# A change to a kernel

A Trainium2 kernel in raw Bass. Each change is traced through the code before it is run; then its result is given, and at the end why.

## The inputs

From the reference program:

~~~python
kernel_name = 'mk_hybrid_d1_jaxref_r8_58bbe9'
~~~

The reference program's inputs, by name, type and shape:

~~~text
L0_attn_a_x: float32 [16, 256, 128]
L0_attn_a_wq: float32 [16, 64, 128]
L0_attn_a_wk: float32 [16, 64, 128]
L0_attn_a_wv: float32 [16, 64, 128]
L0_attn_a_wo: float32 [128, 1024]
L0_attn_b_Wq: float32 [128, 128]
L0_attn_b_Wk: float32 [128, 128]
L0_attn_b_Wv: float32 [128, 128]
L0_attn_b_Wo: float32 [128, 128]
L0_attn_b_bo: float32 [128]
L0_ffn_slot_init: float32 [64, 128]
L0_ffn_w1: float32 [256, 64]
L0_ffn_b1: float32 [64]
L0_ffn_w2: float32 [64, 64]
L0_ffn_b2: float32 [64]
L0_ffn_tau: float32 [1]
L0_ffn_Wih: float32 [384, 128]
L0_ffn_Whh: float32 [384, 128]
L0_ffn_bih: float32 [384]
L0_ffn_bhh: float32 [384]
L0_ffn_wq: float32 [128, 32]
L0_ffn_bq: float32 [32]
L0_ffn_wk: float32 [128, 32]
L0_ffn_bk: float32 [32]
L0_ffn_wv: float32 [128, 128]
L0_ffn_bv: float32 [128]
L0_ffn_ln_g: float32 [128]
L0_ffn_ln_b: float32 [128]
L0_ffn_wvp: float32 [128, 128]
L0_ffn_bvp: float32 [128]
L0_ffn_wo: float32 [128, 128]
L0_ffn_bo: float32 [128]
~~~

## The kernel

This version passes the check below. Parts that the changes do not touch are left out, as marked.

~~~python
import concourse.bass as bass
from concourse import mybir
from contextlib import ExitStack
import numpy as np
F32 = mybir.dt.float32
F16 = mybir.dt.float16
BF16 = mybir.dt.bfloat16
ACT = mybir.ActivationFunctionType
ALU = mybir.AluOpType
X_AXIS = mybir.AxisListType.X
NB, SEQ, D = 16, 256, 128
NT = NB * SEQ // 128
QT = SEQ // 128
H = 16
EA = 64
EB = D // H
GA = H // 4
NS, TOPK, DQ, DH = 64, 8, D // 4, D // 2
EPS = 1e-5
V_UP = 32.0
CHUNKS = 2
CB = NB // CHUNKS
CT = CB * QT
PAIRS = CB // 2
MASKED = -1e30
TAKEN = -3e38
W = EA + 1
ROLLS = H // 2
class Chain:
    def __init__(self, eng, sem):
        self.eng, self.sem, self.count, self.looped = eng, sem, 0, 0
    def link(self, ins):
        self.count += 1
        ins.then_inc(self.sem, 1)
        self.eng.wait_ge(self.sem, self.looped + self.count)
    def enter(self, trip, per):
        self.looped, self.before, self.per = trip * per, self.count, per
    def leave(self, trips):
        assert self.count - self.before == self.per, (self.count - self.before, self.per)
        self.looped, self.count = 0, self.before + trips * self.per
# ... lines 41 to 45 left out
        def put(cond, *new):
            steps.extend((kind, g, n) for kind, n in new if cond)
# ... lines 48 to 59 left out
        put(prepare, ("vlo", 0))
        put(g == 0 and not last, ("norm", 0))
        put(g == 2 and not last, ("renew", 0))
        put(prepare, ("masks", 1))
        put(True, ("later", 1))
        put(prepare, ("max", 1))
        put(True, ("exps", 1), ("exph", 1))
        put(g == 1 and not last, ("xt", 0))
        put(g == 1 and not first, ("project", 0))
        put(last and g == 2, ("ffn_stats", 0), ("ffn_rstd", 0))
        put(last and g == 3, ("set", 0), ("ffn_apply", 0))
    return steps
def b_steps(par, former=True, before=True, third=True, ahead=True, ahead2=True, tail=False):
    one, two = ahead, ahead2
    steps = []
    def put(cond, *names):
        if cond:
            steps.extend((n[0], par, n[1]) if isinstance(n, tuple) else (n, par, 0) for n in names)
    put(two, "norm")
    put(True, "soft")
    put(third, "project")
    put(one, "klow")
    put(True, "shift")
    put(third, "finish")
    put(one, "early")
    put(third, "add")
    put(two, "apply")
    put(former, ("gather", 1))
    put(True, ("weigh", 0))
    put(former, "normal")
    put(True, ("weigh", 1))
    put(one, ("roll", 0), ("roll", 1), "v", "values", ("roll", 2))
    put(before, "yt")
    put(one, ("roll", 3), ("roll", 4))
    put(True, "sumexp")
    put(tail, ("ffn_stats", 0), ("ffn_rstd", 0))
    put(one, ("roll", 5), ("dots", 0))
    put(two, "xt")
    put(one, ("roll", 6))
    put(two, "xlow")
    put(one, ("roll", 7), ("dots", 1), ("flip", 0))
    put(True, ("gather", 0))
    put(one, ("flip", 1))
    put(two, "qk")
    return steps
A_PROLOGUE = [("norm", 3, 0), ("apply", 3, 0), ("xt", 3, 0), ("renew", 3, 0), ("qk", 3, 0), ("qk", 3, 1), ("lo", 3, 0),
              ("lo", 3, 1), ("masks", 3, 0), ("max", 3, 0), ("v", 3, 0), ("vlo", 3, 0), ("masks", 3, 1), ("max", 3, 1)]
A_EPILOGUE = [("normal", 0, 0), ("turn", 0, 0), ("pv", 0, 0), ("pv", 0, 1), ("normal", 1, 0), ("set", 1, 1), ("turn", 1, 0),
              ("ffn_stats", 1, 1), ("ffn_rstd", 1, 1), ("project", 1, 0)]
B_PROLOGUE = [("norm", 0, 0), ("apply", 0, 0), ("xt", 0, 0), ("xlow", 0, 0), ("qk", 0, 0), ("klow", 1, 0), ("early", 1, 0),
              ("v", 1, 0), ("values", 1, 0)]
for m in range(ROLLS):
    B_PROLOGUE += [("roll", 1, m)] + ([("dots", 1, m // 4)] if m % 4 == 3 else [])
B_PROLOGUE += [("flip", 1, 0), ("flip", 1, 1), ("norm", 1, 0), ("apply", 1, 0), ("xt", 1, 0), ("xlow", 1, 0), ("qk", 1, 0)]
B_EPILOGUE = [("project", 0, 0), ("finish", 0, 0), ("add", 0, 0), ("yt", 0, 0), ("gather", 0, 1), ("normal", 0, 0),
              ("ffn_apply", 0, 0), ("ffn_stats", 0, 1), ("ffn_rstd", 0, 1), ("project", 1, 0), ("finish", 1, 0),
              ("add", 1, 0), ("ffn_apply", 0, 1), ("hidden", 0, 0), ("yt", 1, 0),
              ("project", 2, 0), ("finish", 2, 0), ("add", 2, 0)]
R_STEPS = ("qk", "v", "turn", "project", "xt", "yt")
def fills_of(steps):
    return [s for s in steps if s[0] in R_STEPS]
A_PLAN = [(A_PROLOGUE, -1, None), (a_steps(first=True), 0, None), (a_steps(), 1, NB - 2),
          (a_steps(last=True), NB - 1, None), (A_EPILOGUE, NB, None)]
B_PLAN = [(B_PROLOGUE, -1, None),
          (b_steps(0, former=False, before=False, third=False) + b_steps(1, before=False, third=False), 0, None),
          (b_steps(0, third=False) + b_steps(1), 1, None),
          (b_steps(0) + b_steps(1), 2, NB // 2 - 3),
          (b_steps(0, ahead2=False) + b_steps(1, ahead=False, ahead2=False, tail=True), NB // 2 - 1, None),
          (B_EPILOGUE, NB // 2, None)]
F_PLAN = [("stats", 2), ("hidden", 0), ("apply", 1), ("apply", 2), ("logits", 0), ("hidden", 1), ("logits", 1),
          ("topa", 0), ("topb", 0), ("topa", 1), ("expo", 0), ("expo", 1), ("alpha", 0), ("read", 0), ("topb", 1), ("slots", 0),
          ("inputs", 0), ("wih", 0), ("alpha", 1), ("gates", 0), ("candidate", 0), ("read", 1), ("new", 0), ("slots", 1),
          ("qkv", 0), ("inputs", 1), ("scores", 0), ("wih", 1), ("gates", 1), ("probs", 0), ("candidate", 1), ("attend", 0),
          ("new", 1), ("qkv", 1), ("values", 0), ("scores", 1), ("out", 0), ("probs", 1), ("attend", 1), ("add", 0),
          ("values", 1), ("out", 1), ("add", 1)]
EARLY = [(), (("hidden", 0), ("apply", 1))]
PIECES = [(0, CT), (CT, CT - 4), (NT - 4, 4)]
class Fill:
    def __init__(self, number, looped, former):
        self.bank, self.count, self.former = number % 2, number + 1 + looped, former
def run_plan(eng, plan, do, chain=None, per=0):
    number, history = 0, []
    for steps, index, trips in plan:
        mine = fills_of(steps)
        if trips:
            assert len(mine) % 2 == 0 and [f[0] for f in history[-2:]] == mine[-2:]
            with eng.Fori(0, trips) as i:
                if chain:
                    chain.enter(i, per)
                past, k = [(f, index - 1 + i) for f in mine[-2:]], 0
                for step in steps:
                    fill = None
                    if step[0] in R_STEPS:
                        fill = Fill(number + k, i * len(mine), past[-2])
                        past.append((step, index + i))
                        k += 1
                    do(step, index + i, fill)
            if chain:
                chain.leave(trips)
            history += [(f, index + trips - 1) for f in mine]
            number += trips * len(mine)
        else:
            for step in steps:
                fill = None
                if step[0] in R_STEPS:
                    fill = Fill(number, 0, history[-2] if len(history) >= 2 else None)
                    history.append((step, index))
                    number += 1
                do(step, index, fill)
PACK_NAMES = {
# ... lines 170 to 176 left out
def build(nc, x_in, w_in, shapes, scratch, out):
    ctx = ExitStack()
    with ctx:
        def sb(name, shape, dt=F32, stage=ctx):
            return stage.enter_context(nc.sbuf_tensor(name, shape, dt))
        def sem(name):
            return ctx.enter_context(nc.semaphore(name))
# ... lines 184 to 200 left out
        b_w_h, b_w_l = sb("b_w_h", [128, 3, 128], F16), sb("b_w_l", [128, 3, 128], F16)
        w2s = sb("w2s", [NS + 1, NS])
        inv_tau = sb("inv_tau", [NS + 1, 2])
        slot_mean, c1 = sb("slot_mean", [128, 1]), sb("c1", [DH, 1])
        brz = sb("brz", [128, 2])
        gate_h, hn_half = sb("gate_h", [128, 2, NS]), sb("hn_half", [128, NS])
        cmid_rows, wcomb, crow = sb("cmid_rows", [128, 128]), sb("wcomb", [128, 128]), sb("crow", [128, 128])
        wsum = sb("wsum", [128, 128])
        minus_half, eps = sb("minus_half", [128, CT]), sb("eps", [128, CT])
        X = sb("X", [128, NT, D])
        stats, mv = sb("stats", [128, 2 + NT, 6]), sb("mv", [128, 2 + NT, 2])
        veps, rstd = sb("veps", [128, 2 + NT]), sb("rstd", [128, 2 + NT])
        zeros, minus_m, shift = sb("zeros", [128, QT]), sb("minus_m", [128, QT]), sb("shift", [128, QT])
        xn = sb("xn", [128, QT, D])
        gate = sb("gate", [128, 1])
        xhl, a_xhl = sb("xhl", [128, 2, SEQ], F16), sb("a_xhl", [128, 2, SEQ], F16)
        xh, xl = xhl[:, 0, :], xhl[:, 1, :]
        a_vh, a_vl = sb("a_vh", [128, GA, QT, 4, W], F16), sb("a_vl", [128, GA, QT, 4, EA], F16)
        f_h = sb("f_h", [DH + 1, CT * 128])
        f_xs = [sb(f"f_xs{c}", [128, CT, D + 1]) for c in range(CHUNKS)]
        f_p = [sb(f"f_p{c}", [128, PAIRS, 2 * NS]) for c in range(CHUNKS)]
        with ExitStack() as in_f:
            f_xt = sb("f_xt", [128, CT * 128], stage=in_f)
            f_v8 = sb("f_v8", [128, CT, TOPK], stage=in_f)
            f_z = sb("f_z", [128, CT, NS], stage=in_f)
            f_sum = sb("f_sum", [128, CT], stage=in_f)
            CHUNK_BUFFERS = {
# ... lines 228 to 259 left out
        banks = ctx.enter_context(nc.psum_tensor("PS", [128, 8, 512], F32))
        PS = [banks[:, i, :] for i in range(8)]
        R, T, M, O = PS[0:2], PS[2:4], PS[4:6], PS[6:8]
        ROLLED, DOTS = PS[2:5], PS[5]
        TT, MM, OO = banks[:, 2:4, :], banks[:, 4:6, :], banks[:, 6:8, :]
# ... lines 265 to 270 left out
        def mm3(pe, dst, ah, al, bh, bl, start, stop):
            pe.matmul(dst, ah, bh, start=start, stop=False, skip_group_check=True)
            pe.matmul(dst, ah, bl, start=False, stop=False, skip_group_check=True)
            return pe.matmul(dst, al, bh, start=False, stop=stop, skip_group_check=True)
        def wait(eng, semaphore, value):
            if not (isinstance(value, int) and value <= 0):
                eng.wait_ge(semaphore, value)
        def one_tile(t):
            return slice(t, t + 1) if isinstance(t, int) else bass.ds(t, 1)
        def norm_stats(dve, link, X, tile, n, o=0):
            for t in range(n):
                ins = dve.bn_stats(stats[:, o + t, :], X[:, one_tile(tile + t), :].rearrange("p a d -> p (a d)"))
            link(ins)
            dve.memset(gate[:, :], 0.0)
            for t in range(n):
                ins = dve.bn_aggr(mv[:, o + t, :], stats[:, o + t, :])
            return ins
        def norm_rstd(pool, link, n, o=0):
            link(pool.tensor_tensor(veps[:, o:o + n], mv[:, o:o + n, 1], eps[:, 0:n], ALU.add))
            return pool.tensor_tensor(rstd[:, o:o + n], veps[:, o:o + n], minus_half[:, 0:n], ALU.pow)
        def norm_apply(dve, X, tile, n, dst, o=0):
            for t in range(n):
                ins = dve.tensor_scalar(dst[:, t, 0:D], X[:, one_tile(tile + t), :].rearrange("p a d -> p (a d)"),
                                        mv[:, o + t, 0:1], rstd[:, o + t:o + t + 1], ALU.subtract, ALU.mult)
            return ins
# ... lines 296 to 300 left out
        def norm_piece(dve, link, kind, rep, piece):
            tile, n = PIECES[piece]
            k = len(PIECES) * rep + piece + 1
            if kind == "ffn_stats":
                norm_stats(dve, link, X, tile, n, 2 + tile).then_inc(f["stats"], 1)
            else:
                dve.wait_ge(f["rstd"], k)
                first = tile % CT
                norm_apply(dve, X, tile, n, f_xs[tile // CT][:, first:first + n, :], 2 + tile).then_inc(f["normed"], 1)
        def rstd_piece(pool, link, rep, piece):
            tile, n = PIECES[piece]
            pool.wait_ge(f["stats"], len(PIECES) * rep + piece + 1)
            norm_rstd(pool, link, n, 2 + tile).then_inc(f["rstd"], 1)
        a_filled = sem("a_filled")
        a_stats, a_rstd, a_normed = sem("a_stats"), sem("a_rstd"), sem("a_normed")
# ... lines 316 to 320 left out
        def a_read(step, b):
            kind, g, j = step
            u = GA * b + g
            return {"qk": (a_lo, 2 * (u + 1) + j + 1), "v": (a_values, u + 2),
                    "turn": (a_turned, u - 1), "project": (a_added, b), "xt": (a_xl, b + 2)}[kind]
        def half(par):
            return slice(64 * par, 64 * par + 64)
        def causal(pe, banks, width, at, z):
            for part in range(2):
                for par in range(2):
                    dst = banks[par][:, 0:2 * width].rearrange("p (h c) -> p h c", h=2)
                    pe.matmul(dst[:, :, at + 64 * part:at + 64 * part + 64], w["pick"][half(par), 2 * z + part, :],
                              w["tri"][half(par), z:z + 1, :].to_broadcast([64, 2, 64]), start=part == 0, stop=False,
                              skip_group_check=True)
        def a_tensor(pe):
            def do(step, b, fill):
                kind, g, j = step
                u = GA * b + g
                me, nx = g % 2, (g + 1) % 2
                if fill:
                    dst = R[fill.bank]
                    if fill.former:
                        wait(pe, *a_read(*fill.former))
                if kind == "set":
                    if j == 0:
                        pe.wait_ge(a_maxed, 2 * GA * NB)
                    set_tensor(pe, j)
                elif kind == "xt":
# ... lines 349 to 406 left out
                elif kind == "pv":
                    q = j
                    if q == 0:
                        pe.wait_ge(a_values, u)
                        wait(pe, a_normal, u - 1)
                    pe.wait_ge(a_split, 2 * u + q - 1)
                    for h in range(4):
# ... lines 414 to 443 left out
        def a_scalar(act):
            def do(step, b, fill):
                kind, g, j = step
                u = GA * b + g
                me, nx = g % 2, (g + 1) % 2
                if kind in ("xt", "qk", "v", "turn"):
                    act.wait_ge(a_filled, fill.count)
                    src = R[fill.bank]
                if kind == "xt":
                    act.activation(a_xhl[:, 0, :], src[:, 0:SEQ], ACT.Copy).then_inc(a_xh, 1)
                elif kind == "renew":
                    act.wait_ge(a_xl, b + 2)
                    act.activation(xhl[:, :, :], a_xhl[:, :, :], ACT.Copy).then_inc(a_renewed, 1)
                elif kind == "qk":
                    act.activation(a_qk_h[:, nx, j, :, :].rearrange("p z t -> p (z t)"), src[:, :],
                                   ACT.Copy).then_inc(a_hi, 1)
                elif kind == "v":
                    act.activation(a_vh[:, (g + 1) % GA, :, :, 0:EA], src[:, :].rearrange("p (t h e) -> p t h e", t=QT, h=4),
                                   ACT.Copy).then_inc(a_vhi, 1)
                elif kind == "exps":
                    act.wait_ge(a_exp_mm, 2 * u + j + 1)
                    act.activation((a_p0, a_p1)[j][:, me, :, :, :].rearrange("p a h q -> p a (h q)"),
                                   TT[:, :, 0:512 - 256 * j], ACT.Exp, scale=EA ** -0.5)
                elif kind == "exph":
                    act.activation((a_ph0, a_ph1)[j][:, me, :, :, :].rearrange("p a h q -> p a (h q)"),
                                   TT[:, :, 0:512 - 256 * j], ACT.Exp, scale=EA ** -0.5).then_inc(a_exped, 1)
                elif kind == "turn":
                    c = 2 * ((g - 2) % GA)
                    act.activation(a_ot[:, c:c + 2, :], src[:, :].rearrange("p (c t) -> p c t", c=2),
                                   ACT.Copy).then_inc(a_turned, 1)
            run_plan(act, A_PLAN, do)
        def a_vector(dve, chain):
            link, split = chain.link, {}
            def do(step, b, fill):
                kind, g, j = step
                u = GA * b + g
                me, nx = g % 2, (g + 1) % 2
                if kind in ("ffn_stats", "ffn_apply"):
                    if j == 1:
                        dve.wait_ge(a_added, NB - 2)
                    norm_piece(dve, link, kind, 0, j)
                elif kind == "set":
                    set_vector(dve, link, j)
                elif kind == "norm":
                    if isinstance(b, int) and b == 0:
                        dve.wait_ge(x_early, 16)
                    elif not isinstance(b, int) or b > 0:
                        dve.wait_ge(x_late, 16)
                    norm_stats(dve, link, X, (b + 1) * QT, QT).then_inc(a_stats, 1)
                elif kind == "apply":
                    dve.wait_ge(a_rstd, b + 2)
                    norm_apply(dve, X, (b + 1) * QT, QT, xn).then_inc(a_normed, 1)
                elif kind == "xt":
                    dve.wait_ge(a_xh, b + 2)
                    dve.tensor_tensor(a_xhl[:, 1, :], R[fill.bank][:, 0:SEQ], a_xhl[:, 0, :],
                                      ALU.subtract).then_inc(a_xl, 1)
                elif kind == "qk":
                    split[j] = fill.bank
                elif kind == "lo":
                    dve.wait_ge(a_hi, 2 * (u + 1) + j + 1)
                    dve.tensor_tensor(a_qk_l[:, nx, j, :, :].rearrange("p z t -> p (z t)"), R[split[j]][:, :],
                                      a_qk_h[:, nx, j, :, :].rearrange("p z t -> p (z t)"),
                                      ALU.subtract).then_inc(a_lo, 1)
                elif kind == "v":
                    split[2] = fill.bank
                elif kind == "vlo":
                    dve.wait_ge(a_vhi, u + 2)
                    dve.tensor_tensor(a_vl[:, (g + 1) % GA, :, :, :], R[split[2]][:, :].rearrange("p (t h e) -> p t h e", t=QT, h=4),
                                      a_vh[:, (g + 1) % GA, :, :, 0:EA], ALU.subtract).then_inc(a_values, 1)
                elif kind == "max":
                    dve.wait_ge(a_max_mm, 2 * (u + 1) + j + 1)
                    dve.tensor_reduce(a_nm[:, nx, j, :].rearrange("p (a h) -> p a h", a=2)[:, :, 0:2],
                                      MM[:, :, 0:256 * (j + 1)].rearrange("p a (h k) -> p a h k", h=2),
                                      X_AXIS, ALU.max, negate=True).then_inc(a_maxed, 1)
                elif kind == "maxrow":
                    dve.wait_ge(a_row_mm, u + 1)
                    dve.tensor_copy(a_nmt[:, me, :], a_row[:, 0:SEQ]).then_inc(a_maxrow, 1)
                elif kind == "normal":
                    dve.wait_ge(a_pv, 2 * (u - 1))
                    o = OO[:, :, 0:4 * W].rearrange("p q (h e) -> p q h e", h=4)
                    link(dve.reciprocal(a_rs[:, :, :], o[:, :, :, EA:EA + 1].rearrange("p q h a -> p q (h a)")))
                    dve.tensor_tensor(a_o[:, me, :, :, :], o[:, :, :, 0:EA],
                                      a_rs[:, :, :].unsqueeze(3).to_broadcast([128, QT, 4, EA]),
                                      ALU.mult).then_inc(a_normal, 1)
                elif kind == "project":
                    dve.wait_ge(a_filled, fill.count)
                    xb = X[:, bass.ds((b - 1) * QT, QT), :]
                    dve.tensor_tensor(xb, R[fill.bank][:, 0:SEQ].rearrange("p (t d) -> p t d", t=QT), xb,
                                      ALU.add).then_inc(a_added, 1)
            run_plan(dve, A_PLAN, do, chain, 1 + GA)
            dve.wait_ge(a_added, NB)
        def a_gpsimd(pool, chain):
            def do(step, b, fill):
                kind, g, j = step
                u = GA * b + g
                if kind == "ffn_rstd":
                    rstd_piece(pool, chain.link, 0, j)
                elif kind == "norm":
                    pool.wait_ge(a_stats, b + 2)
                    norm_rstd(pool, chain.link, QT).then_inc(a_rstd, 1)
                elif kind == "exph":
                    pool.wait_ge(a_exped, 2 * u + j + 1)
                    p, ph, pl = ((a_p0, a_ph0, a_pl0), (a_p1, a_ph1, a_pl1))[j]
                    pool.tensor_tensor(*(n[:, g % 2, :, :, :].rearrange("p a h q -> p (a h q)") for n in (pl, p, ph)),
                                       ALU.subtract).then_inc(a_split, 1)
            run_plan(pool, A_PLAN, do, chain, 1)
        b_filled = sem("b_filled")
        b_stats, b_rstd, b_normed = sem("b_stats"), sem("b_rstd"), sem("b_normed")
        b_xres, b_kres = sem("b_xres"), sem("b_kres")
        b_xh, b_xl, b_hi, b_lo, b_values = sem("b_xh"), sem("b_xl"), sem("b_hi"), sem("b_lo"), sem("b_values")
        b_rolled, b_multiplied, b_dotted = sem("b_rolled"), sem("b_multiplied"), sem("b_dotted")
        b_maxed, b_shifted, b_exped, b_weighed, b_normal = sem("b_maxed"), sem("b_shifted"), sem("b_exped"), sem("b_weighed"), sem("b_normal")
        b_raised, b_flipped = sem("b_raised"), sem("b_flipped")
        b_gathered, b_summed, b_divided = sem("b_gathered"), sem("b_summed"), sem("b_divided")
        b_stored, b_loaded, b_turned, b_added = sem("b_stored"), sem("b_loaded"), sem("b_turned"), sem("b_added")
        def rolled_values(par, t, h0, n):
            v = b_v[:, par, t, 0:1, h0:h0 + 1]
            return bass.AP(v.tensor, v.offset, [list(v.ap[0]), [1, n], [2 * H, EB], [1, H]])
        def rolled_exps(par, t, h0, n):
            x = b_e[:, par, t, h0:h0 + 1, 0:1]
            return bass.AP(x.tensor, x.offset, [list(x.ap[0]), [H, n], [0, EB], [1, H]])
        def b_read(step, i):
            kind, par, j = step
            b = 2 * i + par
            return {"qk": (b_lo, b + 3), "v": (b_values, b + 2), "yt": (b_turned, b - 1), "project": (b_added, b - 2),
                    "xt": (b_xl, b + 3)}[kind]
        def b_tensor(pe):
            low = [None, None, None]
            def do(step, i, fill):
                kind, par, j = step
                b = 2 * i + par
                nx = 1 - par
                if fill:
                    dst = R[fill.bank]
                    if fill.former:
                        wait(pe, *b_read(*fill.former))
                if kind == "xt":
                    pe.wait_ge(b_normed, b + 3)
# ... lines 582 to 612 left out
                elif kind == "early" or kind == "roll" and j > 0:
                    m = ROLLS * (b + 1) + j
                    if j == 0:
                        pe.wait_ge(b_lo, b + 2)
                    wait(pe, b_multiplied, m - 1 if j < 2 else m - 2)
                    for e in range(2):
                        pe.matmul(ROLLED[j % 3][:, e * SEQ:(e + 1) * SEQ], w["roll"][:, 2 * j + e, :], b_kh[:, nx, :],
# ... lines 620 to 623 left out
                elif kind == "dots":
                    pe.wait_ge(b_multiplied, ROLLS * (b + 1) + 4 * j + 4)
                    wait(pe, b_raised, 2 * (b + 1) + j)
                    for e in range(2):
                        for n in range(4):
# ... lines 629 to 631 left out
                elif kind == "flip":
                    pe.wait_ge(b_raised, 2 * (b + 1) + j + 1)
                    if j == 0:
                        wait(pe, b_exped, b)
                    for t in range(QT):
                        ins = pe.matmul(O[nx][:, t * 256 + 128 * j:t * 256 + 128 * j + 128], b_st[:, j, t * 128:(t + 1) * 128],
# ... lines 638 to 665 left out
        def b_scalar(act):
            bank, low, fresh = [None], [None, None], [None]
            def do(step, i, fill):
                kind, par, j = step
                b = 2 * i + par
                if kind in ("xt", "qk", "yt"):
                    act.wait_ge(b_filled, fill.count)
                    src = R[fill.bank]
                if kind == "xt":
                    low[0] = src[:, 0:SEQ]
                    act.activation(xh[:, :], src[:, 0:SEQ], ACT.Copy).then_inc(b_xh, 1)
                elif kind == "xlow":
                    act.wait_ge(b_xres, b + 3)
                    act.activation(xl[:, :], low[0], ACT.Copy).then_inc(b_xl, 1)
                elif kind == "qk":
                    low[1] = src[:, SEQ:2 * SEQ]
                    act.activation(b_qt[:, par, :], src[:, 0:SEQ], ACT.Copy)
                    act.activation(b_kh[:, par, :], src[:, SEQ:2 * SEQ], ACT.Copy).then_inc(b_hi, 1)
                elif kind == "klow":
                    act.wait_ge(b_kres, b + 2)
                    act.activation(b_kl[:, 1 - par, :], low[1], ACT.Copy).then_inc(b_lo, 1)
                elif kind == "apply":
                    act.wait_ge(b_rstd, b + 3)
                    for t in range(QT):
                        ins = act.activation(xn[:, t, :], X[:, one_tile((b + 2) * QT + t), :].rearrange("p a d -> p (a d)"),
                                             ACT.Identity, scale=rstd[:, t:t + 1], bias=shift[:, t:t + 1])
                    ins.then_inc(b_normed, 1)
                elif kind == "v":
                    fresh[0] = R[fill.bank], fill.count
                elif kind == "values":
                    made, count = fresh[0]
                    act.wait_ge(b_filled, count)
                    wait(act, b_weighed, 2 * b)
                    for n in range(2):
                        ins = act.activation(b_v[:, 1 - par, :, :, n * H:(n + 1) * H],
                                             made[:, 0:SEQ].rearrange("p (t h e) -> p t e h", t=QT, h=H), ACT.Copy)
                    ins.then_inc(b_values, 1)
                elif kind == "dots":
                    act.wait_ge(b_dotted, 2 * (b + 1) + j + 1)
                    act.activation(b_st[:, j, :], DOTS[:, j * SEQ:(j + 1) * SEQ], ACT.Copy).then_inc(b_raised, 1)
                elif kind == "shift":
                    act.wait_ge(b_shifted, b + 1)
                    act.activation(b_e[:, par, :, :, :], O[par][:, :].rearrange("p (t s h) -> p t h s", t=QT, s=H),
                                   ACT.Exp, scale=EB ** -0.5).then_inc(b_exped, 1)
                elif kind == "project":
                    bank[0] = R[fill.bank], fill.count
                elif kind == "add":
                    projected, count = bank[0]
                    act.wait_ge(b_filled, count)
                    act.activation(X[:, bass.ds((b - 3) * QT, QT), :], projected[:, 0:SEQ]
                                   .rearrange("p (t d) -> p t d", t=QT), ACT.Copy).then_inc(b_added, 1)
                elif kind == "hidden":
                    hidden_scalar(act, 0, CHUNKS + 1)
                elif kind == "yt":
                    act.activation(b_yt[:, :], src[:, 0:SEQ], ACT.Copy).then_inc(b_turned, 1)
            run_plan(act, B_PLAN, do)
        def b_vector(dve, chain):
            link = chain.link
            def do(step, i, fill):
                kind, par, j = step
                b = 2 * i + par
                if kind in ("ffn_stats", "ffn_apply"):
                    if kind == "ffn_stats":
                        dve.wait_ge(b_added, (NB // 2, NB - 2)[j])
                    norm_piece(dve, link, kind, 1, j)
                elif kind == "norm":
                    wait(dve, b_rstd, b + 2)
                    norm_stats(dve, link, X, (b + 2) * QT, QT).then_inc(b_stats, 1)
                elif kind == "roll":
                    dve.wait_ge(b_rolled, ROLLS * (b + 1) + j + 1)
                    if j == 0:
                        dve.wait_ge(b_lo, b + 2)
                    if j % 4 == 0:
                        wait(dve, b_dotted, 2 * b + j // 4 + 1)
                    dve.tensor_tensor(b_prod[:, j, :, :], ROLLED[j % 3][:, :].rearrange("p (e t) -> p e t", e=2),
                                      b_qt[:, 1 - par, :].unsqueeze(1).to_broadcast([128, 2, SEQ]),
                                      ALU.mult).then_inc(b_multiplied, 1)
                elif kind == "soft":
                    dve.wait_ge(b_flipped, 2 * (b + 1))
                    sc = O[par][:, :].rearrange("p (t s h) -> p t h s", t=QT, s=H)
                    dve.tensor_reduce(b_nm[:, :, :], sc, X_AXIS, ALU.max, negate=True).then_inc(b_maxed, 1)
                elif kind == "sumexp":
                    dve.wait_ge(b_exped, b + 1)
                    link(dve.tensor_reduce(b_rs[:, par, :, :], b_e[:, par, :, :, :],
                                           X_AXIS, ALU.add))
                    dve.reciprocal(b_rs[:, par, :, :].rearrange("p t h -> p (t h)"),
                                   b_rs[:, par, :, :].rearrange("p t h -> p (t h)")).then_inc(b_divided, 1)
                elif kind == "gather":
                    dve.wait_ge(b_weighed, 2 * b if j else 2 * b + 1)
                    ins = dve.tensor_reduce(b_s[:, par ^ j, j, :], b_w8[:, j, :, :, :].rearrange("p h e s -> p (h e) s"),
                                            X_AXIS, ALU.add)
                    ins.then_inc((b_gathered, b_summed)[j], 1)
            run_plan(dve, B_PLAN, do, chain, 2 * 2)
            dve.wait_ge(b_added, NB)
        def b_gpsimd(pool, chain):
            def do(step, i, fill):
                kind, par, j = step
                b = 2 * i + par
                if kind == "ffn_rstd":
                    rstd_piece(pool, chain.link, 1, j)
                elif kind == "norm":
                    pool.wait_ge(b_stats, b + 3)
                    wait(pool, b_normed, b + 2)
                    pool.tensor_tensor(minus_m[:, :], zeros[:, :], mv[:, 0:QT, 0], ALU.subtract)
                    chain.link(norm_rstd(pool, chain.link, QT))
                    pool.tensor_tensor(shift[:, :], minus_m[:, :], rstd[:, 0:QT], ALU.mult).then_inc(b_rstd, 1)
                elif kind == "normal":
                    pool.wait_ge(b_summed, b)
                    pool.wait_ge(b_divided, b)
                    wait(pool, b_stored, 32 * (b - 1))
                    pool.tensor_tensor(b_o[:, :, :, :].rearrange("p t h e -> p (t h) e"),
                                       b_s[:, 1 - par, :, :].rearrange("p t (h e) -> p (t h) e", e=EB),
                                       b_rs[:, 1 - par, :, :].rearrange("p t h -> p (t h)").unsqueeze(2)
                                       .to_broadcast([128, QT * H, EB]), ALU.mult).then_inc(b_normal, 1)
                elif kind == "weigh":
                    if j == 0:
                        pool.wait_ge(b_exped, b + 1)
                        pool.wait_ge(b_values, b + 1)
                        wait(pool, b_gathered, b)
                    else:
                        wait(pool, b_summed, b)
                    pool.tensor_tensor(b_w8[:, j, :, :, :], rolled_values(par, j, 0, H), rolled_exps(par, j, 0, H),
                                       ALU.mult).then_inc(b_weighed, 1)
            run_plan(pool, B_PLAN, do, chain, 2 * 2)
        GROUPS = CT // 4
        def f_order(t):
            b, q = divmod(t, QT)
            return (b // 2) * 4 + q * 2 + b % 2
        def f_plan(do, rep):
            for kind, c in F_PLAN:
                if (kind, c) not in EARLY[rep]:
                    do(kind, c, c + rep * (len(PIECES) if kind in ("stats", "apply") else CHUNKS) + 1)
        def f_banks(c):
            return PS[4 * c:4 * c + 4], (PS[6:8], PS[4:6])[c]
        def router(pe, c, k, n):
            pe.wait_ge(f["xt_ev"], (k - 1) * GROUPS + n + 1)
            wait(pe, f["gelu"], (k - 1) * GROUPS + n - 1 if (c or n >= 2) else 0)
            pe.matmul(PS[4 - 2 * c + n % 2][0:DH, :], w["w1a"][:, :], f_xt[:, n * 512:(n + 1) * 512],
                      start=True, stop=True).then_inc(f["h_mm"], 1)
        def hidden_tensor(pe, rep, c, k):
            v = chunk[c]
            if c == 0:
                pe.wait_ge(f["normed"], len(PIECES) * rep + 1)
                if rep == 0:
                    pe.wait_ge(a_exped, 2 * GA * NB)
                else:
                    pe.wait_ge(b_multiplied, ROLLS * NB)
                    pe.wait_ge(b_raised, 2 * NB)
                    pe.wait_ge(b_exped, NB)
            else:
                pe.wait_ge(f["normed"], len(PIECES) * rep + 2)
                pe.wait_ge((a_added, b_added)[rep], NB)
            for n in range(GROUPS):
                if c and n == GROUPS - 1:
                    pe.wait_ge(f["normed"], len(PIECES) * rep + 3)
                wait(pe, f["xt_ev"], (k - 1) * GROUPS + n - 1 if (c or n >= 2) else 0)
                for t in range(4):
                    ins = pe.transpose(PS[2 - 2 * c + n % 2][:, t * 128:(t + 1) * 128], v["xs"][:, 4 * n + t, 0:D], ident[:, :])
# ... lines 824 to 827 left out
        def f_tensor(pe, rep):
            def do(kind, c, k):
# ... lines 830 to 832 left out
                B, L = f_banks(c)
# ... lines 834 to 925 left out
        def hidden_scalar(act, c, k):
            for n in range(GROUPS + 1):
                if n < GROUPS:
                    act.wait_ge(f["xt_mm"], (k - 1) * GROUPS + n + 1)
                    act.activation(f_xt[:, n * 512:(n + 1) * 512], PS[2 - 2 * c + n % 2][:, :],
                                   ACT.Copy).then_inc(f["xt_ev"], 1)
                if n == 0 and c:
                    act.wait_ge(f["logit_mm"], k - 1)
                if n >= 1:
                    act.wait_ge(f["h_mm"], (k - 1) * GROUPS + n)
                    act.activation(f_h[0:DH, (n - 1) * 512:n * 512], PS[4 - 2 * c + (n - 1) % 2][0:DH, :],
                                   ACT.Gelu, bias=c1[:, :]).then_inc(f["gelu"], 1)
        def f_scalar(act, rep):
            def do(kind, c, k):
                if kind in ("stats", "apply"):
                    return
                v = chunk[c]
                B = f_banks(c)[0]
                if kind == "hidden":
                    hidden_scalar(act, c, k)
                elif kind == "expo":
                    act.wait_ge(f["shifted"], k)
                    act.activation(v["e"][:, :, :], v["e"][:, :, :], ACT.Exp).then_inc(f["logit_exp"], 1)
                elif kind == "read":
                    act.wait_ge(f["alt_mm"], k)
                    for n in range(2):
                        ins = act.activation(v["alt"][:, 4 * n:4 * n + 4, :].rearrange("p a s -> p (a s)"), B[2 + n][:, :],
                                             ACT.Copy)
                    ins.then_inc(f["alt_ev"], 1)
                elif kind == "inputs":
                    act.wait_ge(f["sit_mm"], k)
                    act.activation(v["sit"][:, :], B[0][:, :], ACT.Copy).then_inc(f["sit"], 1)
                elif kind == "gates":
                    for n, dst in ((0, v["r"]), (1, v["zg"])):
                        act.wait_ge(f["gi_mm"], 3 * (k - 1) + n + 1)
                        act.activation(dst[:, :], B[2 + n][:, :], ACT.Tanh, scale=0.5).then_inc(f["gates_tanh"], 1)
                elif kind == "candidate":
                    act.wait_ge(f["n_in"], k)
                    act.activation(v["n"][:, :], v["n"][:, :], ACT.Tanh, bias=w["bih"][:, 2:3]).then_inc(f["n_tanh"], 1)
                elif kind == "qkv":
                    act.wait_ge(f["qk_mm"], k)
                    act.activation(v["q"][:, :], B[0][0:DQ, :], ACT.Identity, bias=w["bqk"][0:DQ, :]).then_inc(f["q"], 1)
                    act.wait_ge(f["v_mm"], k)
                    act.activation(v["v"][:, :, :].rearrange("p a d -> p (a d)"), B[2][:, :], ACT.Copy).then_inc(f["v"], 1)
                elif kind == "scores":
                    act.wait_ge(f["score"], k)
                    act.activation(v["s"][:, :, :], v["s"][:, :, :], ACT.Exp, scale=DQ ** -0.5).then_inc(f["score_exp"], 1)
                elif kind == "probs":
                    act.wait_ge(f["pt_mm"], k)
                    act.activation(v["pt"][:, :], B[0][:, :], ACT.Copy).then_inc(f["pt"], 1)
                elif kind == "attend":
                    act.wait_ge(f["yt_mm"], k)
                    act.activation(v["yt"][:, :], B[2][:, :], ACT.Copy).then_inc(f["yt"], 1)
            f_plan(do, rep)
        def f_vector(dve, rep, chain):
            link = chain.link
            def pairs(ap):
                return ap.rearrange("p (a d) -> p a d", a=PAIRS)
            def slots(ap):
                return ap.rearrange("p (b s) -> p b s", s=NS)
            def do(kind, c, k):
# ... lines 987 to 989 left out
                B, L = f_banks(c)
# ... lines 991 to 1027 left out
                elif kind == "candidate":
# ... lines 1029 to 1032 left out
                    dve.wait_ge(f["gi_mm"], 3 * k)
                    dve.tensor_tensor(v["n"][:, :], B[1][:, :], v["t"][:, :], ALU.add).then_inc(f["n_in"], 1)
                elif kind == "new":
                    dve.wait_ge(f["n_tanh"], k)
# ... lines 1037 to 1040 left out
                    dve.scalar_tensor_tensor(v["sn"][:, :], v["zg"][:, :], 0.5, v["n"][:, :],
                                             ALU.mult, ALU.add).then_inc(f["new"], 1)
                elif kind == "qkv":
                    dve.wait_ge(f["qk_mm"], k)
                    dve.tensor_scalar(v["k"][:, :], B[0][DQ:2 * DQ, :], w["bqk"][DQ:2 * DQ, :], None, ALU.add).then_inc(f["k"], 1)
                elif kind == "scores":
                    dve.wait_ge(f["score_mm"], k)
                    sc = pairs(B[3][:, 0:PAIRS * NS])
                    link(dve.tensor_reduce(v["m"][:, :], sc, X_AXIS, ALU.max))
                    dve.tensor_tensor(v["s"][:, :, :], sc, v["m"][:, :].unsqueeze(2).to_broadcast([128, PAIRS, NS]),
                                      ALU.subtract).then_inc(f["score"], 1)
                elif kind == "probs":
                    dve.wait_ge(f["score_exp"], k)
# ... lines 1054 to 1077 left out
                elif kind == "add":
                    for n in range(4):
# ... lines 1080 to 1083 left out
                        dve.tensor_tensor(xs, B[n][:, :].rearrange("p (a e) -> p a e", a=2), xs,
                                          ALU.add).then_inc(f["added"], 1)
            f_plan(do, rep)
            dve.wait_ge(f["added"], (rep + 1) * CHUNKS * 4)
        def f_gpsimd(pool, rep, chain):
            def do(kind, c, k):
                if kind == "stats":
                    rstd_piece(pool, chain.link, rep, c)
                elif kind == "attend":
                    pool.wait_ge(f["ystats"], k)
                    norm_rstd(pool, chain.link, PAIRS, c * CT).then_inc(f["yrstd"], 1)
            f_plan(do, rep)
        S1, S2 = PS[4], PS[5]
# ... lines 1097 to 1111 left out
        def set_vector(dve, link, part):
            if part == 0:
# ... lines 1114 to 1120 left out
                dve.tensor_scalar(cmid_rows[:, :], ones[:, :], S1[:, 193:194], w["bvp"], ALU.mult, ALU.add)
                dve.tensor_scalar(wsum[:, :], S1[:, 256:384], w["ln_g"], None, ALU.mult).then_inc(set_ev, 1)
            else:
                link(dve.scalar_tensor_tensor(inv_tau[:, 0:1], w["tau"], -1.0, w["tau"], ALU.mult, ALU.max))
# ... lines 1125 to 1138 left out
        def _(sp):
            early = 2 * QT
            sp.dma_start(X[:, 0:early, :], x_in[:, 0:early, :]).then_inc(x_early, 16)
            for n in ("first", "masks"):
                sp.dma_start(packs[n][:, :], w_in[n]).then_inc(a_loaded, 16)
            sp.dma_start(X[:, early:NT, :], x_in[:, early:NT, :]).then_inc(x_late, 16)
            for n in ("rest", "rolls"):
                sp.dma_start(packs[n][:, :], w_in[n]).then_inc(w_loaded, 16)
# ... lines 1147 to 1156 left out
                    sp.wait_ge(b_turned, b - 1)
                sp.dma_start(b_y[:, b % 2, :, :], slot.rearrange("(t g) s e -> t (g s e)", t=QT)
                             .rearrange("t (p d) -> p t d", d=D)).then_inc(b_loaded, 16)
            for c in range(CHUNKS):
                sp.wait_ge(f["added"], (CHUNKS + c + 1) * 4)
                sp.dma_start(out[:, c * CT:(c + 1) * CT, :], X[:, c * CT:(c + 1) * CT, :]).then_inc(stored, 16)
            sp.wait_ge(stored, 16 * CHUNKS)
        @block.gpsimd
        def _(pool):
            chain = Chain(pool, pool_chain)
            pool.memset(minus_half[:, :], -0.5)
            pool.memset(eps[:, :], EPS)
            pool.memset(zeros[:, :], 0.0)
            pool.memset(ones[:, :], 1.0)
            pool.memset(a_vh[:, :, :, :, EA:W], V_UP)
            pool.memset(a_nm[:, :, :, :], 0.0)
            for v in chunk:
                pool.memset(v["p"][:, :, :], 0.0)
                ins = pool.memset(v["xs"][:, :, D:D + 1], 1.0)
            ins.then_inc(pool_set, 1)
            pool.wait_ge(pool_set, 1)
            a_gpsimd(pool, chain)
            f_gpsimd(pool, 0, chain)
            b_gpsimd(pool, chain)
            f_gpsimd(pool, 1, chain)
        @block.scalar
        def _(act):
            act.wait_ge(dve_set, 1)
            a_scalar(act)
            act.wait_ge(consts_set, 1)
            f_scalar(act, 0)
            b_scalar(act)
            f_scalar(act, 1)
        @block.vector
        def _(dve):
# ... lines 1192 to 1200 left out
            dve.scalar_tensor_tensor(a_wv_l[:, :], w["a_wv"][:, :], V_UP, a_wv_h[:, :],
                                     ALU.mult, ALU.subtract).then_inc(dve_set, 1)
            a_vector(dve, chain)
            f_vector(dve, 0, chain)
# ... lines 1205 to 1207 left out
        def _(pe):
            pe.wait_ge(pool_set, 1)
            pe.wait_ge(dve_set, 1)
            a_tensor(pe)
            pe.wait_ge(consts_set, 1)
            f_tensor(pe, 0)
            b_tensor(pe)
            f_tensor(pe, 1)
# ... lines 1216 to 1237 left out
def kernel(**inputs):
    import concourse.bacc as bacc
    from concourse.bass_utils import run_bass_kernel_spmd
    def get(name):
        return np.asarray(inputs[name])
    def ffn(name):
        return get("L0_ffn_" + name)
    def column(v):
        return v.reshape(-1, 1)
    def flat_t(v):
        return v.reshape(H * EA, D).T
# ... lines 1249 to 1273 left out
    x_in = nc.dram_tensor("x_dram", list(x.shape), F32, kind="ExternalInput").ap()
    w_in = {}
    for pack, names in PACK_NAMES.items():
# ... lines 1277 to 1283 left out
        w_in[pack] = nc.dram_tensor(pack + "_dram", list(a.shape), mybir.dt.from_np(a.dtype), kind="ExternalInput").ap()
    out = nc.dram_tensor("out_dram", list(x.shape), F32, kind="ExternalOutput").ap()
    scratch = nc.dram_tensor("scratch_dram", [2, H, SEQ, EB], F32, kind="Internal").ap()
# ... lines 1287 to 1290 left out
~~~

## The check

Each version is built for the chip and then run in the instruction-level simulator with its race detector on. The run must end, and the outputs must be finite and agree with the reference within bounds. A version can fail by a data race, a semaphore race, a deadlock, NaN or inf, wrong values, a read of memory that it has not written, or a refusal by the build. The simulator fills memory that was never written with NaN and refuses most reads of bytes that still belong to an earlier tile.

## Change 1, to the kernel above

~~~diff
--- before.py
+++ after.py
@@ -69,7 +69,7 @@
         put(last and g == 2, ("ffn_stats", 0), ("ffn_rstd", 0))
         put(last and g == 3, ("set", 0), ("ffn_apply", 0))
     return steps
-def b_steps(par, former=True, before=True, third=True, ahead=True, ahead2=True, tail=False):
+def b_steps(par, former=True, before=True, third=True, ahead=True, ahead2=True, ahead3=True, tail=False):
     one, two = ahead, ahead2
     steps = []
     def put(cond, *names):
@@ -87,9 +87,11 @@
     put(former, ("gather", 1))
     put(True, ("weigh", 0))
     put(former, "normal")
+    put(ahead3, "centre")
     put(True, ("weigh", 1))
     put(one, ("roll", 0), ("roll", 1), "v", "values", ("roll", 2))
     put(before, "yt")
+    put(ahead3, "sums")
     put(one, ("roll", 3), ("roll", 4))
     put(True, "sumexp")
     put(tail, ("ffn_stats", 0), ("ffn_rstd", 0))
@@ -97,6 +99,7 @@
     put(two, "xt")
     put(one, ("roll", 6))
     put(two, "xlow")
+    put(ahead3, "squares")
     put(one, ("roll", 7), ("dots", 1), ("flip", 0))
     put(True, ("gather", 0))
     put(one, ("flip", 1))
@@ -106,11 +109,12 @@
               ("lo", 3, 1), ("masks", 3, 0), ("max", 3, 0), ("v", 3, 0), ("vlo", 3, 0), ("masks", 3, 1), ("max", 3, 1)]
 A_EPILOGUE = [("normal", 0, 0), ("turn", 0, 0), ("pv", 0, 0), ("pv", 0, 1), ("normal", 1, 0), ("set", 1, 1), ("turn", 1, 0),
               ("ffn_stats", 1, 1), ("ffn_rstd", 1, 1), ("project", 1, 0)]
-B_PROLOGUE = [("norm", 0, 0), ("apply", 0, 0), ("xt", 0, 0), ("xlow", 0, 0), ("qk", 0, 0), ("klow", 1, 0), ("early", 1, 0),
+B_PROLOGUE = [("sums", -1, 0), ("centre", -1, 0), ("squares", -1, 0), ("norm", 0, 0), ("apply", 0, 0), ("xt", 0, 0), ("xlow", 0, 0), ("qk", 0, 0), ("klow", 1, 0), ("early", 1, 0),
               ("v", 1, 0), ("values", 1, 0)]
 for m in range(ROLLS):
     B_PROLOGUE += [("roll", 1, m)] + ([("dots", 1, m // 4)] if m % 4 == 3 else [])
-B_PROLOGUE += [("flip", 1, 0), ("flip", 1, 1), ("norm", 1, 0), ("apply", 1, 0), ("xt", 1, 0), ("xlow", 1, 0), ("qk", 1, 0)]
+B_PROLOGUE += [("flip", 1, 0), ("flip", 1, 1), ("sums", 0, 0), ("centre", 0, 0), ("squares", 0, 0), ("norm", 1, 0), ("apply", 1, 0),
+               ("xt", 1, 0), ("sums", 1, 0), ("centre", 1, 0), ("xlow", 1, 0), ("squares", 1, 0), ("qk", 1, 0)]
 B_EPILOGUE = [("project", 0, 0), ("finish", 0, 0), ("add", 0, 0), ("yt", 0, 0), ("gather", 0, 1), ("normal", 0, 0),
               ("ffn_apply", 0, 0), ("ffn_stats", 0, 1), ("ffn_rstd", 0, 1), ("project", 1, 0), ("finish", 1, 0),
               ("add", 1, 0), ("ffn_apply", 0, 1), ("hidden", 0, 0), ("yt", 1, 0),
@@ -123,8 +127,10 @@
 B_PLAN = [(B_PROLOGUE, -1, None),
           (b_steps(0, former=False, before=False, third=False) + b_steps(1, before=False, third=False), 0, None),
           (b_steps(0, third=False) + b_steps(1), 1, None),
-          (b_steps(0) + b_steps(1), 2, NB // 2 - 3),
-          (b_steps(0, ahead2=False) + b_steps(1, ahead=False, ahead2=False, tail=True), NB // 2 - 1, None),
+          (b_steps(0) + b_steps(1), 2, NB // 2 - 4),
+          (b_steps(0) + b_steps(1, ahead3=False), NB // 2 - 2, None),
+          (b_steps(0, ahead2=False, ahead3=False) + b_steps(1, ahead=False, ahead2=False, ahead3=False, tail=True),
+           NB // 2 - 1, None),
           (B_EPILOGUE, NB // 2, None)]
 F_PLAN = [("stats", 2), ("hidden", 0), ("apply", 1), ("apply", 2), ("logits", 0), ("hidden", 1), ("logits", 1),
           ("topa", 0), ("topb", 0), ("topa", 1), ("expo", 0), ("expo", 1), ("alpha", 0), ("read", 0), ("topb", 1), ("slots", 0),
@@ -210,7 +216,9 @@
         X = sb("X", [128, NT, D])
         stats, mv = sb("stats", [128, 2 + NT, 6]), sb("mv", [128, 2 + NT, 2])
         veps, rstd = sb("veps", [128, 2 + NT]), sb("rstd", [128, 2 + NT])
-        zeros, minus_m, shift = sb("zeros", [128, QT]), sb("minus_m", [128, QT]), sb("shift", [128, QT])
+        minus_share, x_sum, x_square = sb("minus_share", [128, QT]), sb("x_sum", [128, QT]), sb("x_square", [128, QT])
+        x_unused = sb("x_unused", [128, D])
+        minus_m, shift = sb("minus_m", [128, QT]), sb("shift", [128, QT])
         xn = sb("xn", [128, QT, D])
         gate = sb("gate", [128, 1])
         xhl, a_xhl = sb("xhl", [128, 2, SEQ], F16), sb("a_xhl", [128, 2, SEQ], F16)
@@ -549,6 +557,7 @@
             run_plan(pool, A_PLAN, do, chain, 1)
         b_filled = sem("b_filled")
         b_stats, b_rstd, b_normed = sem("b_stats"), sem("b_rstd"), sem("b_normed")
+        b_sums, b_centred, b_squared = sem("b_sums"), sem("b_centred"), sem("b_squared")
         b_xres, b_kres = sem("b_xres"), sem("b_kres")
         b_xh, b_xl, b_hi, b_lo, b_values = sem("b_xh"), sem("b_xl"), sem("b_hi"), sem("b_lo"), sem("b_values")
         b_rolled, b_multiplied, b_dotted = sem("b_rolled"), sem("b_multiplied"), sem("b_dotted")
@@ -684,6 +693,18 @@
                 elif kind == "klow":
                     act.wait_ge(b_kres, b + 2)
                     act.activation(b_kl[:, 1 - par, :], low[1], ACT.Copy).then_inc(b_lo, 1)
+                elif kind == "sums":
+                    for t in range(QT):
+                        ins = act.activation(x_unused[:, :], X[:, one_tile((b + 3) * QT + t), :].rearrange("p a d -> p (a d)"),
+                                             ACT.Copy, accum_out=x_sum[:, t:t + 1])
+                    ins.then_inc(b_sums, 1)
+                elif kind == "squares":
+                    act.wait_ge(b_centred, b + 4)
+                    wait(act, b_stats, b + 3)
+                    for t in range(QT):
+                        ins = act.activation(x_unused[:, :], X[:, one_tile((b + 3) * QT + t), :].rearrange("p a d -> p (a d)"),
+                                             ACT.Square, bias=minus_m[:, t:t + 1], accum_out=x_square[:, t:t + 1])
+                    ins.then_inc(b_squared, 1)
                 elif kind == "apply":
                     act.wait_ge(b_rstd, b + 3)
                     for t in range(QT):
@@ -730,7 +751,8 @@
                     norm_piece(dve, link, kind, 1, j)
                 elif kind == "norm":
                     wait(dve, b_rstd, b + 2)
-                    norm_stats(dve, link, X, (b + 2) * QT, QT).then_inc(b_stats, 1)
+                    dve.wait_ge(b_squared, b + 3)
+                    dve.tensor_scalar(veps[:, 0:QT], x_square[:, :], 1.0 / D, EPS, ALU.mult, ALU.add).then_inc(b_stats, 1)
                 elif kind == "roll":
                     dve.wait_ge(b_rolled, ROLLS * (b + 1) + j + 1)
                     if j == 0:
@@ -755,7 +777,7 @@
                     ins = dve.tensor_reduce(b_s[:, par ^ j, j, :], b_w8[:, j, :, :, :].rearrange("p h e s -> p (h e) s"),
                                             X_AXIS, ALU.add)
                     ins.then_inc((b_gathered, b_summed)[j], 1)
-            run_plan(dve, B_PLAN, do, chain, 2 * 2)
+            run_plan(dve, B_PLAN, do, chain, 2)
             dve.wait_ge(b_added, NB)
         def b_gpsimd(pool, chain):
             def do(step, i, fill):
@@ -766,9 +788,11 @@
                 elif kind == "norm":
                     pool.wait_ge(b_stats, b + 3)
                     wait(pool, b_normed, b + 2)
-                    pool.tensor_tensor(minus_m[:, :], zeros[:, :], mv[:, 0:QT, 0], ALU.subtract)
-                    chain.link(norm_rstd(pool, chain.link, QT))
+                    chain.link(pool.tensor_tensor(rstd[:, 0:QT], veps[:, 0:QT], minus_half[:, 0:QT], ALU.pow))
                     pool.tensor_tensor(shift[:, :], minus_m[:, :], rstd[:, 0:QT], ALU.mult).then_inc(b_rstd, 1)
+                elif kind == "centre":
+                    pool.wait_ge(b_sums, b + 4)
+                    pool.tensor_tensor(minus_m[:, :], x_sum[:, :], minus_share[:, :], ALU.mult).then_inc(b_centred, 1)
                 elif kind == "normal":
                     pool.wait_ge(b_summed, b)
                     pool.wait_ge(b_divided, b)
@@ -786,7 +810,7 @@
                         wait(pool, b_summed, b)
                     pool.tensor_tensor(b_w8[:, j, :, :, :], rolled_values(par, j, 0, H), rolled_exps(par, j, 0, H),
                                        ALU.mult).then_inc(b_weighed, 1)
-            run_plan(pool, B_PLAN, do, chain, 2 * 2)
+            run_plan(pool, B_PLAN, do, chain, 2)
         GROUPS = CT // 4
         def f_order(t):
             b, q = divmod(t, QT)
@@ -1166,7 +1190,7 @@
             chain = Chain(pool, pool_chain)
             pool.memset(minus_half[:, :], -0.5)
             pool.memset(eps[:, :], EPS)
-            pool.memset(zeros[:, :], 0.0)
+            pool.memset(minus_share[:, :], -1.0 / D)
             pool.memset(ones[:, :], 1.0)
             pool.memset(a_vh[:, :, :, :, EA:W], V_UP)
             pool.memset(a_nm[:, :, :, :], 0.0)
~~~

### Trace

1. The hunks in order.
 - `b_steps` gains `ahead3` and the steps "centre", "sums" and "squares".
 - `B_PROLOGUE` gains three such triples, and "norm" stays.
 - `B_PLAN` shortens the loop to `NB // 2 - 4` trips and unrolls index 6.
 - Buffers: `zeros` goes; `minus_share`, `x_sum`, `x_square` (`[128, QT]`) and `x_unused` (`[128, D]`) come.
 - Semaphores: `b_sums`, `b_centred`, `b_squared`.
 - ACT: "sums" and "squares" read `X` and write `x_unused` and the two accumulators.
 - DVE: "norm" no longer runs `norm_stats`; it writes `veps[:, 0:QT]` from `x_square`. The chain constant becomes 2.
 - Pool: "norm" reads `veps`; "centre" writes `minus_m`. The chain constant becomes 2.
 - The memset of `zeros` becomes one of `minus_share`.

2. Plan bounds. The loop starts at index 2 with 16 // 2 - 4 = 4 trips, so i = 2..5, followed by 6 and 7 unrolled. "sums" at b handles tile b + 3. The last tile, 15, needs b = 12, which is i = 6, par 0, where `b_steps(0)` keeps `ahead3`. At b = 13, `ahead3=False`, while "norm" still handles tile 15. Fills per index are unchanged, so the parity assertion in `run_plan` holds.

3. Chain constants. On DVE one looped b now links once, in "sumexp"; two b per trip give 2. On Pool one b links once, after the `pow`; that also gives 2. `leave` asserts exactly this, and both match.

4. Semaphore counts in the prologue. ("sums", -1, 0) at index -1 gives b = -3 and tile 0. "centre" waits `b_sums` >= 1; "squares" waits `b_centred` >= 1 and skips `b_stats` >= 0. ("norm", 0, 0) has b = -2 and waits `b_squared` >= 1. Next, sums(0) has b = -2, tile 1, counts 2; its "squares" waits `b_stats` >= 1, which norm(0) has raised. norm(1) has b = -1 and waits `b_squared` >= 2. sums(1) has tile 2, counts 3. At b = 0, "norm" waits `b_squared` >= 3 and "centre" waits `b_sums` >= 4. At b = 12, "centre" waits 16, the sixteenth sum. Each semaphore has one incrementing engine. The counts agree.

5. Can the new waits close a cycle? At step b Pool runs norm, weigh 0, normal, centre, weigh 1. "centre" needs ACT's "sums", which follows ACT's shift, apply, values and yt. "values" waits `b_weighed` >= 2b, met by the earlier step, and "apply" waits `b_rstd`, met by Pool's norm(b). ACT's "squares" needs only "centre" and DVE's norm(b), both earlier in the plan. No printed wait points forward to weigh 1 of the same b. The PE lines for "v" and "yt" are partly left out, but no printed line makes a cycle.

6. Reuse of the single buffers in the steady state.
 - `x_sum`: sums(b) overwrites what centre(b - 1) read; ACT passed `act.wait_ge(b_centred, b + 4)` in squares(b - 1) first. Ordered.
 - `x_square`: `wait(act, b_stats, b + 3)` puts the DVE read before the overwrite.
 - `minus_m`: centre(b) follows the shift of norm(b), because "sums" follows "apply", which waited `b_rstd` >= b + 3. The earlier "squares" read precedes through `b_squared`, `b_stats`.
 - `veps`: DVE waits `b_rstd` >= b + 2 before rewriting.
 - `rstd`: Pool keeps `wait(pool, b_normed, b + 2)`.

7. `x_unused` is written by successive ACT activations and read by none. The Trainium skill gives ScalarE a strict FIFO queue, so the later write does not pass the earlier one; its content does not matter.

8. Operands and values. ACT may take a `[128, 1]` bias and an accumulator output. The skill's ScalarE page says the accumulator output adds the fp32 results along the free dimension, so `x_sum` is the row sum, `minus_m` = -mean and `x_square` the centred sum of squares. Then `veps` = var + EPS, the former formula. `minus_share` is set by Pool before `pool.wait_ge(pool_set, 1)`.

9. Who writes `X` before the first "sums"? The previous statistics ran on DVE, after `f_vector`, whose last line is `dve.wait_ge(f["added"], (rep + 1) * CHUNKS * 4)`, and DVE itself makes the additions. The new reader is ACT. Its body is `f_scalar(act, 0)` followed directly by `b_scalar(act)`, and `f_scalar` ends with `f_plan(do, rep)` and no wait on `f["added"]`. `b_scalar` starts `run_plan(act, B_PLAN, do)`, whose first ACT step is "sums" at b = -3, with no wait at all: it reads `X` tiles 0 and 1 at once.

10. Does an earlier ACT wait cover it? The last ACT work in `F_PLAN` is ("attend", 1): `act.wait_ge(f["yt_mm"], k)`, then the copy into `v["yt"]`. After it the plan still has ("add", 0), ("values", 1), ("out", 1), ("add", 1). DVE's ("add", 0) writes `xs` by `dve.tensor_tensor(xs, B[n]..., xs, ALU.add).then_inc(f["added"], 1)`. That `xs` is in `X`, judging by the sync engine, which waits on `f["added"]` and then stores `X` to `out`; the line naming `xs` is left out. ("add", 0) stands after ("attend", 1) in DVE's plan, so `yt_mm` for chunk 1 needs only DVE work before it. Tiles 0 and 1 belong to chunk 0 and are rewritten by ("add", 0). The PE lines of "attend" are left out; nothing printed makes `yt_mm` wait for `f["added"]`.

11. Does the rest of the first triple add the order? "centre" waits only `b_sums` on Pool, and Pool's `f_gpsimd` ends with no wait on `f["added"]`. "squares" waits `b_centred` >= 1 and skips `b_stats`. So the squares of tiles 0 and 1 read `X` unordered as well. DVE's first "norm", which sits behind the `f["added"]` wait, comes only later. From ("sums", 0, 0) on, ACT has passed "apply", hence `b_rstd`, `b_stats` and DVE's `f["added"]` wait, so tiles 1 and later are ordered.

12. Within phase B, "add" on ACT rewrites `X` tile b - 3 and "sums" reads tile b + 3: different tiles and the same engine. No fault there.

13. Weighing. The counts, plan bounds, chains and buffer reuse hold. The first ACT reads of `X` lost the order that DVE's own queue and its wait on `f["added"]` had given. DVE's ("add", 0) read-modify-write of the same bytes may be in flight or not yet run. Stale sums would also give wrong statistics, but a race detector meets the unordered pair first. The forecast is a data race on `X` between ACT's opening "sums" and "squares" and DVE's "add" of the preceding phase.

Verdict before the run: it fails with a data race (chance of passing: 8 in 100).

### Result

The version failed with a data race.

~~~text
RaceCondition: Single-core race (core 0)
READ(X) without proper synchronization with prior op WRITE(X) which is DVE instruction #912, but this READ is only synchronized with DVE instructions through #903.
Prior Instruction I-2041 : DVE TensorTensor wait:S[f_out_mm]>=1 out=[dt.float32@X_set:[[4096, 128], [512, 2], [1, 256]]] in=[dt.float32@PS_set:[[4096, 128], [1, 512]], dt.float32@X_set:[[4096, 128], [512, 2], [1, 256]]] op=AluOpType.add  update:S[f_added]++1
Current Instruction I-868 : ACT Activation out=[dt.float32@x_unused_set:[[128, 128], [1, 128]], dt.float32@x_sum_set:[[2, 128], [1, 1]]] in=[dt.float32@X_set:[[4096, 128], [1, 128]], 0, 1, 0] func=ActivationFunctionType.Copy 
~~~

## Trying a fix

Steps 9 to 11 found it: reader I-868 is ACT's "sums" (`x_sum`, `x_unused`), unflagged writer I-2041 (DVE #912) the "add" raising `f_added`; ACT is synchronized only through #903. One `f["added"]` wait before `run_plan(act, B_PLAN, do)` covers both "sums" and "squares".

~~~diff
--- before.py
+++ after.py
@@ -740,4 +740,5 @@
                 elif kind == "yt":
                     act.activation(b_yt[:, :], src[:, 0:SEQ], ACT.Copy).then_inc(b_turned, 1)
+            act.wait_ge(f["added"], CHUNKS * 4)
             run_plan(act, B_PLAN, do)
         def b_vector(dve, chain):
~~~

Both chunks add four times, so count 8 covers every addition to `X` in the first pass, and ACT's queue carries that order to its later reads. DVE already waits for 8 there. A deadlock is unlikely: after ("attend", 1) no printed ACT step feeds the remaining additions. The main risk is a second fault in the single buffers or accumulator outputs that the first race hid. Chance of passing: 87 in 100.

The patched version failed with a data race.

~~~text
RaceCondition: Single-core race (core 0)
WRITE(x_unused) without proper synchronization with prior op WRITE(x_unused) which is Activation instruction #585, but this WRITE is only synchronized with Activation instructions through #584.
Prior Instruction I-869 : ACT Activation wait:S[f_added]>=8 out=[dt.float32@x_unused_set:[[128, 128], [1, 128]], dt.float32@x_sum_set:[[2, 128], [1, 1]]] in=[dt.float32@X_set:[[4096, 128], [1, 128]], 0, 1, 0] func=ActivationFunctionType.Copy 
Current Instruction I-870 : ACT Activation out=[dt.float32@x_unused_set:[[128, 128], [1, 128]], dt.float32@x_sum_set+1:[[2, 128], [1, 1]]] in=[dt.float32@X_set+128:[[4096, 128], [1, 128]], 0, 1, 0] func=ActivationFunctionType.Copy  update:S[b_sums]++1
~~~

### A second try, on top of the first

The first fault is gone: I-869 carries `wait:S[f_added]>=8` and the detector passes its read of `X`. A fault it hid shows. I-869 and I-870 are the t = 0 and t = 1 activations of "sums". Both write the whole of `x_unused`; I-870 is synchronized through #584, and its predecessor is #585. Step 7 let ScalarE's FIFO order those writes, but the detector wants a semaphore for completion. The change's single `x_unused[:, :]` in the `t` loops set it off; "squares" has the same slip. Between steps `b_centred` and `b_rstd` already order the writes. Each activation must therefore raise its semaphore and the next wait for it. With QT = 2, "centre" and "norm" then wait for QT * (b + 4) and QT * (b + 3). Separate buffers would also do, but need SBUF whose free total is not printed.

~~~diff
--- before.py
+++ after.py
@@ -696,14 +696,17 @@
                 elif kind == "sums":
                     for t in range(QT):
-                        ins = act.activation(x_unused[:, :], X[:, one_tile((b + 3) * QT + t), :].rearrange("p a d -> p (a d)"),
-                                             ACT.Copy, accum_out=x_sum[:, t:t + 1])
-                    ins.then_inc(b_sums, 1)
+                        if t > 0:
+                            act.wait_ge(b_sums, QT * (b + 3) + t)
+                        act.activation(x_unused[:, :], X[:, one_tile((b + 3) * QT + t), :].rearrange("p a d -> p (a d)"),
+                                       ACT.Copy, accum_out=x_sum[:, t:t + 1]).then_inc(b_sums, 1)
                 elif kind == "squares":
                     act.wait_ge(b_centred, b + 4)
                     wait(act, b_stats, b + 3)
                     for t in range(QT):
-                        ins = act.activation(x_unused[:, :], X[:, one_tile((b + 3) * QT + t), :].rearrange("p a d -> p (a d)"),
-                                             ACT.Square, bias=minus_m[:, t:t + 1], accum_out=x_square[:, t:t + 1])
-                    ins.then_inc(b_squared, 1)
+                        if t > 0:
+                            act.wait_ge(b_squared, QT * (b + 3) + t)
+                        act.activation(x_unused[:, :], X[:, one_tile((b + 3) * QT + t), :].rearrange("p a d -> p (a d)"),
+                                       ACT.Square, bias=minus_m[:, t:t + 1],
+                                       accum_out=x_square[:, t:t + 1]).then_inc(b_squared, 1)
                 elif kind == "apply":
                     act.wait_ge(b_rstd, b + 3)
@@ -753,5 +756,5 @@
                 elif kind == "norm":
                     wait(dve, b_rstd, b + 2)
-                    dve.wait_ge(b_squared, b + 3)
+                    dve.wait_ge(b_squared, QT * (b + 3))
                     dve.tensor_scalar(veps[:, 0:QT], x_square[:, :], 1.0 / D, EPS, ALU.mult, ALU.add).then_inc(b_stats, 1)
                 elif kind == "roll":
@@ -793,5 +796,5 @@
                     pool.tensor_tensor(shift[:, :], minus_m[:, :], rstd[:, 0:QT], ALU.mult).then_inc(b_rstd, 1)
                 elif kind == "centre":
-                    pool.wait_ge(b_sums, b + 4)
+                    pool.wait_ge(b_sums, QT * (b + 4))
                     pool.tensor_tensor(minus_m[:, :], x_sum[:, :], minus_share[:, :], ALU.mult).then_inc(b_centred, 1)
                 elif kind == "normal":
~~~

Each second activation now waits for the first, so its write to `x_unused` is ordered in both loops. The new risk is the counts: at b = -3 ACT waits for 1 and "centre" for 2; at b = 12 "centre" waits for 32, twice sixteen tiles. "norm" at b = -2 waits for 2. No cross-engine wait is added and no SBUF is needed. A further hidden fault remains possible. Chance of passing: 87 in 100.

The patched version passed the check.

The run confirms that the waits and scaled counts pass together; the patched version was not run on a chip. The `f["added"]` wait cures the race on `X`. The waits inside the `t` loops give more order than the values need, since nothing reads `x_unused`, and serve only the check. "Each activation must therefore raise" is too strong: one slice per `t` needs no such wait. The "squares" hunk was not tested alone.

## Why change 1 failed

Two rules decide the case. The first comes from the message, and the Trainium skill's architecture page agrees: engines run in parallel and synchronize only through semaphores. Before the change, the statistics read `X` on DVE behind `dve.wait_ge(f["added"], (rep + 1) * CHUNKS * 4)`, and ACT's "apply" reached `X` only through `b_rstd`, itself behind `b_stats`. After it, ACT's first "sums" reads `X` with no such wait, so a chip could read the tiles before the residual add; that was not run on a chip.

The second comes from the second message: queue order does not count as completion, so two ScalarE writes to the same bytes need a wait or an explicit drain between them to pass the check (it is no rule for TensorE matmuls of one row tile: those of `mm3` write one `dst` in turn with neither). The kernel's "apply" met this rule by writing `xn[:, t, :]`, a separate slice for each `t`. Nothing reads `x_unused`, so this second pair changes no value.

The trace in hindsight. The forecast was right about the first failure. Step 9 decided it: `f_scalar` has no wait on `f["added"]`, and "sums" at b = -3 has no wait at all. Step 10 rested on left-out lines: the one naming `xs` and PE's "attend". The first message settles what matters there: the add writes `X`, and ACT is not synchronized with it.

Step 7's reuse of `x_unused` does not pass the check, so step 13 is wrong that the buffer reuse holds: the first race hid the second one, between the two activations of one "sums". The step is right that the content does not matter, but a FIFO queue is not the order that the detector asks for.

Step 11's "tiles 1 and later are ordered" mixes two units: it holds in step 4's count, where tile 1 is the second pair, but not in the 128-row tiles of its own "tiles 0 and 1". ("sums", 0, 0) has b = -2 and reads `X` tiles 2 and 3; tile 1 belongs to the first, unordered pair.

The chain counts of 2 and the loop of 4 trips recount correctly, and the patched version keeps both.

To carry over. When a read of a shared buffer moves to another engine, check whether the waits in that engine's queue order it, directly or through other engines, after the last writes of those bytes, since the old reader's wait does not move with it. Check a new scratch buffer in SBUF too: even if nothing reads it, repeated writes by one engine need separate bytes, a wait or an explicit drain to pass this check.
